# A change to a kernel

A Trainium2 kernel in raw Bass for eight cores. Each change is traced through the code before it is run; then its result is given, and at the end why.

## The inputs

From the reference program:

~~~python
kernel_name = 'mk_adaln_d1_jaxref_1024_99edf8'
def setup_inputs(seed: int = 0):
    np.random.seed(seed)
    _w = jnp.asarray
    def _L0_attn_setup():
        import jax, jax.numpy as jnp
        import numpy as np
        DIM, HEADS, HEAD_DIM, FEAT, WS = (1024, 8, 128, 64, 7)
        B, N = (2, 4096)
        key = jax.random.key(seed)
        k0, k1, k2, k3, k4 = jax.random.split(key, 5)
        x = jax.random.normal(k0, (B, N, DIM), jnp.float32)
        w_qkv = jax.random.normal(k1, (DIM, 3 * DIM), jnp.float32) / np.sqrt(DIM)
        proj = jnp.linalg.qr(jax.random.normal(k2, (HEAD_DIM, FEAT), jnp.float32))[0]
        w_out = jax.random.normal(k3, (DIM, DIM), jnp.float32) / np.sqrt(DIM)
        b_out = jax.random.normal(k4, (DIM,), jnp.float32) * 0.01
        return {'x': x, 'w_qkv': w_qkv, 'proj': proj, 'w_out': w_out, 'b_out': b_out}
    _L0_attn_in = _L0_attn_setup()
    def _L0_ffn_setup():
        import jax, jax.numpy as jnp
        import numpy as np
        EPS = 1e-12
        def rms_norm(t, gamma):
            n = jnp.maximum(jnp.linalg.norm(t, axis=-1, keepdims=True), EPS)
            scale = jnp.sqrt(jnp.asarray(t.shape[-1], t.dtype))
            return t / n * scale * gamma
        key = jax.random.key(seed)
        ks = jax.random.split(key, 4)
        b, s, d = (4, 4096, 1024)
        e, t = (8, 512)
        hidden = 4 * d
        return {'x': jax.random.normal(ks[0], (b, s, d), dtype=jnp.float32), 'gamma_x': jnp.ones((d,), dtype=jnp.float32), 'gamma_slot': jnp.ones((d,), dtype=jnp.float32), 'slot_embeds': jax.random.normal(ks[1], (e, t, d), dtype=jnp.float32), 'w1': jax.random.normal(ks[2], (d, hidden), dtype=jnp.float32) * (1.0 / np.sqrt(d)), 'w2': jax.random.normal(ks[3], (hidden, d), dtype=jnp.float32) * (1.0 / np.sqrt(hidden))}
    _L0_ffn_in = _L0_ffn_setup()
    _L0_c = _w((lambda *s: np.random.randn(*s).astype(np.float32) * 0.05)(8, 1024))
    _L0_wmod = _w((lambda *s: np.random.randn(*s).astype(np.float32) * 0.05)(1024, 6 * 1024) * (1024 ** -0.5))
    _d = {
        "L0_attn_x": _L0_attn_in["x"],
        "L0_attn_w_qkv": _L0_attn_in["w_qkv"],
        "L0_attn_proj": _L0_attn_in["proj"],
        "L0_attn_w_out": _L0_attn_in["w_out"],
        "L0_attn_b_out": _L0_attn_in["b_out"],
        "L0_ffn_gamma_x": _L0_ffn_in["gamma_x"],
        "L0_ffn_gamma_slot": _L0_ffn_in["gamma_slot"],
        "L0_ffn_slot_embeds": _L0_ffn_in["slot_embeds"],
        "L0_ffn_w1": _L0_ffn_in["w1"],
        "L0_ffn_w2": _L0_ffn_in["w2"],
        "L0_c": _L0_c,
        "L0_wmod": _L0_wmod,
    }
    _x0 = _d["L0_attn_x"]
    _d["L0_attn_x"] = jax.random.normal(jax.random.fold_in(jax.random.key(seed), 1), (8, 2048, 1024), dtype=_x0.dtype)
    del _x0
    return _d
~~~

## The kernel

This version passes the check below. Parts that the changes do not touch are left out, as marked.

~~~python
import math
import numpy as np
import ml_dtypes
from contextlib import ExitStack
import concourse.bass as bass
import concourse.mybir as mybir
from concourse.bass_utils import run_bass_kernel_spmd
F32 = mybir.dt.float32
BF16 = mybir.dt.bfloat16
AF = mybir.ActivationFunctionType
ALU = mybir.AluOpType
AX = mybir.AxisListType
N = 2048
D = 1024
NT = N // 128
# ... lines 16 to 19 left out
S = 4096
SC = S // 128
# ... lines 22 to 66 left out
def build():
# ... lines 68 to 92 left out
    dr["L_sp"] = nc.dram_tensor("L_sp", [SC, 128, N], F32, kind="Internal").ap()
# ... lines 94 to 96 left out
    dr["pr_sp"] = nc.dram_tensor("pr_sp", [128, SC * D], BF16, kind="Internal").ap()
# ... lines 98 to 100 left out
    with g:
# ... lines 102 to 107 left out
        def sem(name):
            return g.enter_context(nc.semaphore(name))
# ... lines 110 to 116 left out
        rscale_all = sb("rscale_all", (128, SC), F32)
        ssq_se = sb("ssq_se", (128, SC), F32)
# ... lines 119 to 916 left out
                        phi_exp(s // 4 + 1, 2 * (s % 4) + 1)
                    if 1 <= s <= NA:
                        z_log(s - 1, 0)
                        z_inv(s - 1, 0)
                        z_log(s - 1, 1)
                        z_inv(s - 1, 1)
                    if 0 <= t1 < NT:
                        e.wait_ge(h_ok, t1 + 1)
                        e.activation(trash[:], h_t[t1 % 2], AF.Square, scale=1.0 / 32,
                                     accum_out=qh[:, t1:t1 + 1]).then_inc(sqh_ok, 1)
                    if t2 >= 0:
                        e.wait_ge(x_mm, X_NO[("t", t2)] + 1)
                        e.activation(xn_v[:, :, t2 * 128:(t2 + 1) * 128],
                                     bt2.rearrange("p (j n) -> p j n", n=128), AF.Copy
                                     ).then_inc(x_ev, 1)
                    if 1 <= s < 9:
                        e.wait_ge(sx_in, 16 * s)
                        e.activation(se_x, se_x, AF.Square, scale=1.0 / 32,
                                     accum_out=ssq_se[:, s - 1:s]).then_inc(se_sq, 1)
                    if s == 10:
                        e.wait_ge(se_mx, 1)
                        e.activation(ssq_se[:, 0:8], ssq_se[:, 0:8], AF.Ln, scale=2.0 ** 40
                                     ).then_inc(se_ln, 1)
                        e.wait_ge(se_ln, 1)
                        e.activation(rscale_all[:, 0:8], ssq_se[:, 0:8], AF.Exp, scale=-0.5,
                                     bias=l20_col[:, 0:1]).then_inc(rs_ok, 1)
        g_front.close()
        reg_f = sb("reg_f", (128, 16 * D), BF16)
        reg_a = sb("reg_a", (128, 16 * D), BF16)
        reg_s = sb("reg_s", (128, 2 * DJ * 512), BF16)
        reg_e = sb("reg_e", (128, 2 * N), BF16)
        m_run = sb("m_run", (128, N), F32)
        rm_rep = sb("rm_rep", (128, N), F32)
        nmx = sb("nmx", (128, SC), F32)
        zsum = sb("zsum", (128, SC), F32)
        rz = sb("rz", (128, NT), F32)
        rm_col = sb("rm_col", (128, NT), F32)
        bank = [ps("bank%d" % i, (128, 512), F32) for i in range(8)]
        se_g = [reg_h[:, i * 4096:(i + 1) * 4096] for i in range(2)]
        l_sb = [reg_h[:, 8192 + i * 4096:8192 + (i + 1) * 4096].bitcast(F32) for i in range(2)]
        a_sm = [reg_e[:, i * N:(i + 1) * N] for i in range(2)]
        a_tm = [reg_a[:, i * 8192:(i + 1) * 8192] for i in range(2)]
        sl = [reg_s[:, i * 4096:(i + 1) * 4096] for i in range(2)]
        p_t = [bank[4 + i][:, 0:512].bitcast(BF16) for i in range(2)]
        def w1_at(hc, j):
            r = reg_f if hc < 16 else xn_fm
            c = (hc % 16) * 1024 + j * 128
            return r[:, c:c + 128]
        w2_home = [a_tm[0], a_tm[1], xn_tm[:, 0:8192], xn_tm[:, 8192:16384]]
        def w2_at(hc, half):
            c = (hc % 8) * 1024 + half * 512
            return w2_home[hc // 8][:, c:c + 512]
        def proc_at(sc, half):
            r = reg_f if sc < 16 else xn_fm
            c = (sc % 16) * 1024 + half * 512
            return r[:, c:c + 512]
        p_stage = [reg_e[:, i * 1024:(i + 1) * 1024] for i in range(4)]
        l_ring = ([reg_e[:, 0:4096].bitcast(F32), m_run[:, 0:2048]]
                  + [xn_tm[:, i * 4096:(i + 1) * 4096].bitcast(F32) for i in range(4)]
                  + [reg_a[:, i * 4096:(i + 1) * 4096].bitcast(F32) for i in range(2)])
        w_blk = [reg_s[:, 0:8192], reg_h[:, 0:8192], reg_h[:, 8192:16384]]
        x2_t = [reg_a[:, 8192 + i * 2048:8192 + (i + 1) * 2048].bitcast(F32) for i in range(2)]
        o_t = [reg_a[:, 12288 + i * 2048:12288 + (i + 1) * 2048].bitcast(F32) for i in range(2)]
        z_sl = sb("z_sl", (128, CB), F32)
        gb_rep = sb("gb_rep", (128, D), F32)
        zg_t = reg_a[:, 8192:9216].bitcast(F32)
        gb_w = reg_a[:, 8192:16384]
        gb_silu = reg_s[:, 4096:5120]
        se_st = [rm_rep[:, i * D:(i + 1) * D] for i in range(2)]
        st_in = [sem("st_in%d" % i) for i in range(2)]
        gbw_in = sem("gbw_in")
        gbs_ok = sem("gbs_ok")
        gb_mm = sem("gb_mm")
        gb_ok = sem("gb_ok")
        l_mm = sem("l_mm")
        l_cp = sem("l_cp")
        l_out = [sem("l_out%d" % i) for i in range(2)]
        nm_ok = sem("nm_ok")
        m_ok = sem("m_ok")
        ex_ok = sem("ex_ok")
# ... lines 997 to 1002 stand in the diff
        sl_in = [sem("sl_in%d" % i) for i in range(2)]
        w1_in = [sem("w1_in%d" % i) for i in range(4)]
        w2_in = [sem("w2_in%d" % i) for i in range(4)]
        h_mm = sem("h_mm")
        h_act = sem("h_act")
        p_mm = sem("p_mm")
        p_ev = sem("p_ev")
        pr_out = [sem("pr_out%d" % i) for i in range(4)]
        pr_in = [sem("pr_in%d" % i) for i in range(3)]
        rt_mm = sem("rt_mm")
        rd_ok = sem("rd_ok")
        rb_mm = sem("rb_mm")
        rb_ev = sem("rb_ev")
        lb_in = [sem("lb_in%d" % i) for i in range(8)]
        sub_ok = sem("sub_ok")
        w_ok = sem("w_ok")
        zs_ok = sem("zs_ok")
        z_mm = sem("z_mm")
        rz_ok = sem("rz_ok")
        o_mm = sem("o_mm")
        o_ev = sem("o_ev")
# ... lines 1024 to 1029 stand in the diff
            return n % 2 if n < 4 else 2 + (n - 4) % 6
        def ring_use(n):
            return n // 2 if n < 4 else (n - 4) // 6
        with nc.Block("moe") as blk:
            @blk.sync
            def _(e):
                def load_slots(i):
                    if i >= 10:
# ... lines 1038 to 1043 stand in the diff
                    e.wait_ge(l_cp, 4 * i + 4)
# ... lines 1045 to 1050 stand in the diff
                        e.dma_start(dr["sl_sp"][gq], sl[gq % 2]).then_inc(sl_out[gq % 2], 16)
                e.wait_ge(l_mm, 4 * SC)
                e.wait_ge(w1_cv, 128)
                for k in range(2):
                    e.dma_start(xn_fm[:, k * 8192:(k + 1) * 8192],
                                dr["w1_bf"][:, (k + 2) * 8192:(k + 3) * 8192]
                                ).then_inc(w1_in[k + 2], 16)
                e.wait_ge(w2_cv, 256)
                e.wait_ge(d_mm, 56)
                e.dma_start(w2_home[0], dr["w2_bf"][:, 0:8192]).then_inc(w2_in[0], 16)
                e.wait_ge(d_mm, 64)
                for k in range(1, 4):
                    e.dma_start(w2_home[k], dr["w2_bf"][:, k * 8192:(k + 1) * 8192]
                                ).then_inc(w2_in[k], 16)
                for i in range(2):
                    e.wait_ge(sl_out[i], 16 * 3)
                for k in range(8):
                    if k >= 1 and k + 1 < 8:
                        e.wait_ge(h_mm, HC * k)
                        e.dma_start(sl[(k + 1) % 2], dr["sl_sp"][GO[k + 1]]
                                    ).then_inc(sl_in[(k + 1) % 2], 16)
                    if k == 7:
                        for i in range(4):
                            e.wait_ge(pr_out[i], 16 * 7)
                        e.wait_ge(h_mm, HC * 7 + 16)
                        e.dma_start(reg_f[:], dr["pr_sp"][:, 0:16 * D]).then_inc(pr_in[0], 16)
                        e.wait_ge(h_mm, HC * 8)
                        e.dma_start(xn_fm[:, 0:4 * D], dr["pr_sp"][:, 16 * D:20 * D]
                                    ).then_inc(pr_in[1], 16)
                        e.dma_start(xn_fm[:, 8 * D:16 * D], dr["pr_sp"][:, 24 * D:32 * D]
                                    ).then_inc(pr_in[2], 16)
                    else:
                        for st in range(4):
                            t = 4 * k + st
                            e.wait_ge(p_ev, 2 * t + 2)
                            c = slot_of(k, st) * D
                            e.dma_start(dr["pr_sp"][:, c:c + D], p_stage[st]
                                        ).then_inc(pr_out[st], 16)
                e.wait_ge(p_mm, SC)
                for n in range(4, 4 * CNB):
                    if n >= 10:
                        e.wait_ge(w_ok, n - 5)
                    b, c = n // 4, n % 4
                    e.dma_start(l_ring[ring_at(n)].rearrange("p (s t) -> p s t", t=CB),
                                dr["L_sp"][8 * c:8 * c + 8, :, b * CB:(b + 1) * CB]
                                .rearrange("s p t -> p s t")).then_inc(lb_in[ring_at(n)], 16)
                for half in range(2):
                    e.wait_ge(o_ev, NT + half)
                    e.dma_start(dr["out"][(NT - 1) * 128:NT * 128, half * 512:(half + 1) * 512],
                                o_t[(NT - 1) % 2][:, half * 512:(half + 1) * 512]
                                ).then_inc(last_out, 16)
                e.wait_ge(last_out, 32)
            @blk.gpsimd
            def _(e):
                def cast_w(n):
                    c = (n % 16) * 2048
                    if n < 8:
                        e.dma_start(reg_f[:, c:c + 2048], dr["w1"][:, c:c + 2048]
                                    ).then_inc(w1_in[n // 4], 16)
                    elif n < 16:
                        e.dma_start(dr["w1_bf"][:, c:c + 2048], dr["w1"][:, c:c + 2048]
                                    ).then_inc(w1_cv, 16)
                    else:
                        e.dma_start(dr["w2_bf"][:, c:c + 2048], dr["w2"][:, c:c + 2048]
                                    ).then_inc(w2_cv, 16)
                e.dma_start(gb_w[:, 0:4096], dr["wmod"][5, 0]).then_inc(gbw_in, 16)
                e.dma_start(gb_w[:, 4096:8192], dr["wmod"][5, 1]).then_inc(gbw_in, 16)
                for i in range(SC):
                    e.wait_ge(l_mm, 4 * i + 4)
                    if i % 4 == 3 and i // 4 + 2 < 8:
                        g_ = i // 4 + 2
                        e.dma_start(se_g[g_ % 2], dr["se_t"][g_]).then_inc(se_in[g_ % 2], 16)
                    if 4 <= i < 12:
                        cast_w(i - 4)
                    elif 12 <= i < 20:
                        cast_w(2 * i - 16)
                        cast_w(2 * i - 15)
                    elif 20 <= i < 28:
                        cast_w(i + 4)
                e.wait_ge(rt_mm, 4)
                for i in range(2):
                    e.wait_ge(l_out[i], 16 * (SC // 2))
                for i in range(4):
                    e.wait_ge(pr_out[i], 16 * 7)
                for n in range(4):
                    if n >= 2:
                        e.wait_ge(w_ok, n - 1)
                    e.dma_start(l_ring[n % 2].rearrange("p (s t) -> p s t", t=CB),
                                dr["L_sp"][8 * n:8 * n + 8, :, 0:CB]
                                .rearrange("s p t -> p s t")).then_inc(lb_in[n % 2], 16)
                e.wait_ge(p_mm, SC)
                for i in range(NT):
                    if i >= 2:
                        e.wait_ge(o_ev, i - 1)
                    e.dma_start(x2_t[i % 2], dr["x2_sp"][i * 128:(i + 1) * 128, :]
                                ).then_inc(x2_in[i % 2], 16)
                    if i >= 1:
                        e.wait_ge(o_ev, i)
                        e.dma_start(dr["out"][(i - 1) * 128:i * 128, :], o_t[(i - 1) % 2]
                                    ).then_inc(o_out[(i - 1) % 2], 16)
                for i in range(2):
                    e.wait_ge(o_out[i], 16 * (NT // 2 - i))
            @blk.tensor
            def _(e):
                def logits(i):
                    for nb in range(4):
                        if i >= 1:
                            e.wait_ge(l_cp, 4 * (i - 1) + nb + 1)
                        for j in range(DJ):
                            if i % 4 == 0 and nb == 0:
                                e.wait_ge(se_fold, 8 * (i // 4) + j + 1)
                            c = j * 512 + (i % 4) * 128
                            mm = e.matmul(bank[nb][:, 0:512], se_g[(i // 4) % 2][:, c:c + 128],
                                          xn_fm[:, j * N + nb * 512:j * N + (nb + 1) * 512],
                                          start=(j == 0), stop=(j == DJ - 1))
# ... lines 1166 to 1174 stand in the diff
                                             a_sm[i % 2][:, nt * 128:(nt + 1) * 128], ident_bf[:])
                        tr.then_inc(t_mm, 1)
# ... lines 1177 to 1183 stand in the diff
                        e.wait_ge(gb_ok, n + 1)
                    for nt in range(NT):
                        mm = e.matmul(bank[6 + n % 2][:, 0:512],
                                      xn_tm[:, nt * D + dt * 128:nt * D + (dt + 1) * 128],
                                      a_tm[q % 2][:, nt * 512:(nt + 1) * 512],
                                      start=(nt == 0), stop=(nt == NT - 1))
                    mm.then_inc(d_mm, 1)
                def hidden(k, hc):
                    u = HC * k + hc
                    if k == 0 and hc % 8 == 0:
                        e.wait_ge(w1_in[hc // 8], 64 if hc < 16 else 16)
                    if hc == 0 and k >= 2:
                        e.wait_ge(sl_in[k % 2], 16 * (k // 2))
                    if hc == 0 and k < 2:
                        e.wait_ge(d_ev, 56 + 8 * k)
                    if u < 4:
                        e.wait_ge(l_cp, 4 * SC - 3 + u)
                    else:
                        e.wait_ge(h_act, u - 3)
                    for j in range(DJ):
                        mm = e.matmul(bank[u % 4][:, 0:512], w1_at(hc, j),
                                      sl[k % 2][:, j * 512:(j + 1) * 512],
                                      start=(j == 0), stop=(j == DJ - 1))
                    mm.then_inc(h_mm, 1)
                def expert_out(k, st):
                    t = 4 * k + st
                    if t == 4:
                        e.wait_ge(rb_ev, 4)
# ... lines 1212 to 1218 stand in the diff
                        if st == 0:
                            e.wait_ge(h_act, HC * k + hc + 1)
                        if t == 0 and hc % 8 == 0:
                            e.wait_ge(w2_in[hc // 8], 16)
                        for half in range(2):
                            mm = e.matmul(bank[4 + 2 * (t % 2) + half][:, 0:512],
                                          reg_h[:, hc * 512 + st * 128:hc * 512 + (st + 1) * 128],
                                          w2_at(hc, half), start=(hc == 0), stop=(hc == HC - 1))
                    mm.then_inc(p_mm, 1)
                def max_transpose():
                    e.wait_ge(p_ev, 8)
                    for q in range(4):
                        for t4 in range(4):
                            c = (q * 4 + t4) * 128
                            tr = e.transpose(bank[4 + q][:, t4 * 128:(t4 + 1) * 128],
                                             m_run[:, c:c + 128], ident_f32[:])
                        tr.then_inc(rt_mm, 1)
                def max_spread():
                    for q in range(4):
                        e.wait_ge(rd_ok, q + 1)
                        mm = e.matmul(bank[4 + q][:, 0:512], ones_f32[:, 0:128],
                                      rm_rep[:, q * 512:(q + 1) * 512], start=True, stop=True)
                        mm.then_inc(rb_mm, 1)
                def combine(i):
                    b, ti = i // 2, i % 2
                    if i == 0:
                        for q in range(3):
                            e.wait_ge(pr_in[q], 16)
                    if i >= 3:
                        e.wait_ge(o_ev, i - 2)
                    elif i == 2:
                        e.wait_ge(p_ev, 2 * 31)
                    if i == NT - 1:
                        for half in range(2):
                            for m, s in enumerate(CORD):
                                mm = e.matmul(bank[2 * (i % 3) + half][:, 0:512],
                                              w_blk[b % 3][:, s * CB + ti * 128:
                                                           s * CB + (ti + 1) * 128],
                                              proc_at(s, half), start=(m == 0),
                                              stop=(m == SC - 1))
                            mm.then_inc(o_mm, 1)
                        return
                    for m, s in enumerate(CORD):
                        if ti == 0 and s % 8 == 0:
                            e.wait_ge(w_ok, 4 * b + s // 8 + 1)
                        if i == 0 and m == SC - 4:
                            e.wait_ge(p_ev, 2 * SC)
                        for half in range(2):
                            mm = e.matmul(bank[2 * (i % 3) + half][:, 0:512],
                                          w_blk[b % 3][:, s * CB + ti * 128:s * CB + (ti + 1) * 128],
                                          proc_at(s, half), start=(m == 0), stop=(m == SC - 1))
                    mm.then_inc(o_mm, 1)
                def denom(b):
                    e.wait_ge(zs_ok, b + 1)
                    if b >= 1:
                        e.wait_ge(rz_ok, b)
                    for ti in range(2):
                        mm = e.matmul(bank[6][:, ti:ti + 1], z_sl[:, ti * 128:(ti + 1) * 128],
                                      ones_f32[:, 0:1], start=True, stop=True)
                    mm.then_inc(z_mm, 1)
                def gate_rows():
                    e.wait_ge(gbw_in, 32)
                    e.wait_ge(gbs_ok, 1)
                    for h in range(2):
                        for kk in range(DJ):
                            c = h * 4096 + kk * 512
                            mm = e.matmul(bank[6 + h][:, 0:512],
                                          gb_silu[:, kk * 128:(kk + 1) * 128],
                                          gb_w[:, c:c + 512],
                                          start=(kk == 0), stop=(kk == DJ - 1))
                        mm.then_inc(gb_mm, 1)
                for i in range(SC):
                    logits(i)
                    if i == 4:
                        gate_rows()
                    if i >= 1:
                        to_tokens(i - 1)
                    if i >= 5:
                        dispatch(2 * (i - 5))
                        dispatch(2 * (i - 5) + 1)
                dispatch(54)
                dispatch(55)
                to_tokens(SC - 1)
                for hc in range(4):
                    hidden(0, hc)
                for n in range(56, 64):
                    dispatch(n)
                for hc in range(4, HC):
                    hidden(0, hc)
                for st in range(4):
                    expert_out(0, st)
                for k in range(1, 8):
                    for hc in range(HC):
                        hidden(k, hc)
                        if k == 1 and hc == 7:
                            max_transpose()
                        if k == 1 and hc == 23:
                            max_spread()
                    for st in range(4):
                        expert_out(k, st)
                for b in range(CNB):
                    combine(2 * b)
                    denom(b)
                    combine(2 * b + 1)
            @blk.vector
            def _(e):
                def fold_se(g_):
                    e.wait_ge(se_in[g_ % 2], 16 * (g_ // 2 + 1))
                    for j in range(DJ):
                        e.tensor_scalar(se_g[g_ % 2][:, j * 512:(j + 1) * 512],
                                        se_g[g_ % 2][:, j * 512:(j + 1) * 512],
                                        gprod_col[:, j:j + 1], None, ALU.mult).then_inc(se_fold, 1)
                def neg_max(i):
                    e.wait_ge(l_cp, 4 * i + 4)
                    e.tensor_reduce(nmx[:, i:i + 1], l_sb[i % 2], AX.X, ALU.max, negate=True
                                    ).then_inc(nm_ok, 1)
                def keep_max(i):
                    if i == 0:
                        e.tensor_copy(m_run[:], l_sb[0]).then_inc(m_ok, 1)
                    else:
                        e.tensor_tensor(m_run[:], m_run[:], l_sb[i % 2], ALU.max).then_inc(m_ok, 1)
                def normalize(i):
                    e.wait_ge(ex_ok, i + 1)
                    e.reciprocal(zsum[:, i:i + 1], zsum[:, i:i + 1])
                    e.drain()
                    e.tensor_scalar(a_sm[i % 2], a_sm[i % 2], zsum[:, i:i + 1], None, ALU.mult
                                    ).then_inc(nrm_ok, 1)
                def ev_tokens(i):
# ... lines 1347 to 1354 stand in the diff
                            p_t[pk].rearrange("p (n s) -> p n s", s=128)).then_inc(t_ev, 1)
                def ev_slots(n):
                    q, dt = n // 8, n % 8
                    e.wait_ge(d_mm, n + 1)
                    if dt == 0 and q >= 2:
                        e.wait_ge(sl_out[q % 2], 16 * (q // 2))
                    e.tensor_scalar(sl[q % 2][:, dt * 512:(dt + 1) * 512], bank[6 + n % 2][:, 0:512],
                                    gx_col[:, dt:dt + 1], None, ALU.mult).then_inc(d_ev, 1)
                def ev_expert(k, st):
                    t = 4 * k + st
                    e.wait_ge(p_mm, t + 1)
                    if k < 7 and k >= 1:
                        e.wait_ge(pr_out[st], 16 * k)
                    for half in range(2):
                        dst = (p_stage[st][:, half * 512:(half + 1) * 512] if k < 7
                               else proc_at(slot_of(k, st), half))
                        e.tensor_tensor(dst, bank[4 + 2 * (t % 2) + half][:, 0:512],
                                        gb_rep[:, half * 512:(half + 1) * 512], ALU.mult
                                        ).then_inc(p_ev, 1)
                def shift(n):
                    b = n // 4
                    e.wait_ge(lb_in[ring_at(n)], 16 * (ring_use(n) + 1))
                    lv = l_ring[ring_at(n)].rearrange("p (s t) -> p s t", t=CB)
                    e.tensor_tensor(lv, lv, rm_rep[:, b * CB:(b + 1) * CB].unsqueeze(1)
                                    .broadcast_to([128, 8, CB]), ALU.subtract).then_inc(sub_ok, 1)
                def denom_sum(b):
                    e.wait_ge(w_ok, 4 * b + 4)
                    if b >= 1:
                        e.wait_ge(z_mm, b)
                    e.tensor_reduce(z_sl[:], w_blk[b % 3].rearrange("p (s t) -> p t s", t=CB),
                                    AX.X, ALU.add).then_inc(zs_ok, 1)
                def denom_rcp(b):
                    e.wait_ge(z_mm, b + 1)
                    e.reciprocal(rz[:, 2 * b:2 * b + 2], bank[6][:, 0:2]).then_inc(rz_ok, 1)
                    e.drain()
                def ev_out(i):
                    e.wait_ge(o_mm, i + 1)
                    e.wait_ge(x2_in[i % 2], 16 * (i // 2 + 1))
                    if i >= 2:
                        e.wait_ge(o_out[i % 2], 16 * (i // 2))
                    for half in range(2):
                        if i == NT - 1 and half == 1:
                            e.wait_ge(o_mm, NT + 1)
                        ev = e.scalar_tensor_tensor(
                            o_t[i % 2][:, half * 512:(half + 1) * 512],
                            bank[2 * (i % 3) + half][:, 0:512], rz[:, i:i + 1],
                            x2_t[i % 2][:, half * 512:(half + 1) * 512], ALU.mult, ALU.add)
                        if half == 1 or i == NT - 1:
                            ev.then_inc(o_ev, 1)
                def gate(h):
                    gm = zg_t[:]
                    gh = gb_rep[:, h * 512:(h + 1) * 512]
                    e.wait_ge(gb_mm, 2)
                    e.tensor_scalar(gm, bank[6 + h][:, 0:512], -1.0, None, ALU.mult)
                    e.drain()
                    e.scalar_tensor_tensor(gm, gm, 0.25, bank[6 + h][:, 0:512], ALU.max, ALU.max)
                    e.drain()
                    e.scalar_tensor_tensor(gh, bank[6 + h][:, 0:512], 0.0, gm,
                                           ALU.is_ge, ALU.mult)
                    e.drain()
                    e.scalar_tensor_tensor(gh, gh, 2.0, gm, ALU.mult, ALU.subtract
                                           ).then_inc(gb_ok, 1)
                def floor_ssq(q):
                    e.wait_ge(se_sq, 4 * q + 4)
                    e.tensor_scalar(ssq_se[:, 4 * q:4 * q + 4], ssq_se[:, 4 * q:4 * q + 4],
                                    QTINY, None, ALU.max).then_inc(se_mx, 1)
                e.tensor_copy(gb_silu.rearrange("p (k o) -> p k o", o=128),
                              silu_bf[:].unsqueeze(2).broadcast_to([128, DJ, 128])
                              ).then_inc(gbs_ok, 1)
                for i in range(SC):
                    neg_max(i)
                    if i >= 1:
                        ev_tokens(i - 1)
                    keep_max(i)
                    normalize(i)
                    if i >= 5:
                        ev_slots(2 * (i - 5))
                        ev_slots(2 * (i - 5) + 1)
                    if i == 4:
                        gate(0)
                        e.drain()
                        gate(1)
                        e.drain()
                    if i % 4 == 2 and i // 4 + 1 < 8:
                        fold_se(i // 4 + 1)
                    if i % 4 == 3 and i // 4 + 2 < 8:
                        floor_ssq(i // 4 + 2)
                ev_slots(54)
                ev_slots(55)
                ev_tokens(SC - 1)
                for n in range(56, 64):
                    ev_slots(n)
                for st in range(4):
                    ev_expert(0, st)
                for q in range(4):
                    e.wait_ge(rt_mm, q + 1)
                    e.tensor_reduce(rm_col[:, 4 * q:4 * q + 4],
                                    bank[4 + q][:, 0:512].rearrange("p (t s) -> p t s", s=128),
                                    AX.X, ALU.max)
                e.drain()
                for nt in range(NT):
                    dg = e.tensor_scalar(rm_rep[:, nt * 128:(nt + 1) * 128], ident_f32[:],
                                         rm_col[:, nt:nt + 1], None, ALU.mult)
                    if nt % 4 == 3:
                        dg.then_inc(rd_ok, 1)
                for q in range(4):
                    e.wait_ge(rb_mm, q + 1)
                    e.tensor_copy(rm_rep[:, q * 512:(q + 1) * 512], bank[4 + q][:, 0:512]
                                  ).then_inc(rb_ev, 1)
                for k in range(1, 7):
                    for st in range(4):
                        ev_expert(k, st)
                e.drain()
                shift(0)
                shift(1)
                ev_expert(7, 0)
                shift(2)
                shift(3)
                ev_expert(7, 1)
                ev_expert(7, 2)
                denom_sum(0)
                ev_expert(7, 3)
                for b in range(CNB):
                    if b + 1 < CNB:
                        for c in range(4):
                            shift(4 * (b + 1) + c)
                    denom_rcp(b)
                    ev_out(2 * b)
                    if b + 1 < CNB:
                        denom_sum(b + 1)
                    ev_out(2 * b + 1)
            @blk.scalar
            def _(e):
                def copy_logits(i):
                    if i >= 2:
                        e.wait_ge(l_out[i % 2], 16 * (i // 2))
                        e.wait_ge(m_ok, i - 1)
                    for nb in range(4):
                        e.wait_ge(l_mm, 4 * i + nb + 1)
                        e.activation(l_sb[i % 2][:, nb * 512:(nb + 1) * 512], bank[nb][:, 0:512],
                                     AF.Copy, scale=rscale_all[:, i:i + 1]).then_inc(l_cp, 1)
# ... lines 1496 to 1502 stand in the diff
                    e.wait_ge(st_in[i % 2], 16 * ((i - 8) // 2 + 1))
                    e.activation(se_st[i % 2], se_st[i % 2], AF.Square, scale=1.0 / 32,
                                 accum_out=ssq_se[:, i:i + 1]).then_inc(se_sq, 1)
                def slot_roots(q):
                    c = ssq_se[:, 4 * q:4 * q + 4]
                    e.wait_ge(se_mx, q)
                    e.activation(c, c, AF.Ln, scale=2.0 ** 40).then_inc(se_ln, 1)
                    e.wait_ge(se_ln, q)
                    e.activation(rscale_all[:, 4 * q:4 * q + 4], c, AF.Exp, scale=-0.5,
                                 bias=l20_col[:, 0:1]).then_inc(rs_ok, 1)
                for i in range(SC):
                    if i % 4 == 0:
                        e.wait_ge(rs_ok, max(1, i // 4))
                    copy_logits(i)
                    exp_logits(i)
                    if i + 8 < SC:
                        square_slots(i + 8)
                    if i % 4 == 3 and i // 4 + 2 < 8:
                        slot_roots(i // 4 + 2)
                e.preload_act_table_set("gelu_and_others")
                for k in range(8):
                    for hc in range(HC):
                        u = HC * k + hc
                        if k == 0 and hc == 16:
                            e.wait_ge(m_ok, SC)
                            for i in range(2):
                                e.wait_ge(l_out[i], 16 * (SC // 2))
                        e.wait_ge(h_mm, u + 1)
                        e.activation(reg_h[:, hc * 512:(hc + 1) * 512], bank[u % 4][:, 0:512],
                                     AF.Gelu).then_inc(h_act, 1)
                e.preload_act_table_set("natural_log_exp_and_others")
                for n in range(4 * CNB):
                    b, c = n // 4, n % 4
                    e.wait_ge(sub_ok, n + 1)
                    if c == 0 and b in (1, 2):
                        e.wait_ge(p_mm, SC)
                    if c == 0 and b >= 3:
                        e.wait_ge(o_mm, 2 * (b - 2))
                        e.wait_ge(zs_ok, b - 2)
                    e.activation(w_blk[b % 3][:, c * 2048:(c + 1) * 2048], l_ring[ring_at(n)],
                                 AF.Exp).then_inc(w_ok, 1)
    return nc
_CACHE = {}
def _consts():
    ident = np.eye(128)
    ones = np.ones((128, 128))
    jl = np.arange(128)[:, None]
    nl = np.arange(QT)[None, :]
    masks = [np.abs(jl + ks(i) - nl - qs(i)) <= 3 for i in (0, 1, NA - 1)]
    return {
        "ident_bf": ident.astype(BF), "ident_f32": ident.astype(np.float32),
        "ones_bf": ones.astype(BF), "ones_f32": ones.astype(np.float32),
        "mask": np.concatenate(masks, axis=1).astype(np.float32),
    }
def make_in_maps(inputs):
    x = np.ascontiguousarray(np.asarray(inputs["L0_attn_x"], np.float32))
    c = np.asarray(inputs["L0_c"], np.float32)
    w_qkv = np.asarray(inputs["L0_attn_w_qkv"], np.float32)
    def rows_first(w):
        return np.ascontiguousarray(
            np.asarray(w, np.float32).reshape(DJ, 128, D).transpose(1, 0, 2).reshape(128, DJ * D))
    def heads_first(w):
        return np.ascontiguousarray(
            w.reshape(DJ, 128, H, 128).transpose(3, 0, 2, 1).reshape(128, DJ * D))
    base = {
        "wv": rows_first(w_qkv[:, 2 * D:3 * D]),
        "wkT": heads_first(w_qkv[:, D:2 * D]),
        "wqT": heads_first(w_qkv[:, 0:D]),
        "proj": np.ascontiguousarray(inputs["L0_attn_proj"], dtype=np.float32),
        "w_out": rows_first(inputs["L0_attn_w_out"]),
        "b_out": np.tile(np.asarray(inputs["L0_attn_b_out"], np.float32).reshape(1, D), (128, 1)),
        "gx_col": np.ascontiguousarray(
            np.asarray(inputs["L0_ffn_gamma_x"], np.float32).reshape(DJ, 128).T),
        "gs_col": np.ascontiguousarray(
            np.asarray(inputs["L0_ffn_gamma_slot"], np.float32).reshape(DJ, 128).T),
        "slot_embeds": np.ascontiguousarray(
            np.asarray(inputs["L0_ffn_slot_embeds"], np.float32).reshape(S, D)),
        "se_t": np.ascontiguousarray(
            np.asarray(inputs["L0_ffn_slot_embeds"], np.float32).reshape(8, 512, DJ, 128)
            .transpose(0, 3, 2, 1).reshape(8, 128, DJ * 512)),
# ... lines 1583 to 1606 left out
~~~

## The check

Each version is built for the chip and then run in the instruction-level simulator with its race detector on. The run must end, and the outputs must be finite and agree with the reference within bounds. A version can fail by a data race, a semaphore race, a deadlock, NaN or inf, wrong values, a read of memory that it has not written, or a refusal by the build. The simulator fills memory that was never written with NaN and refuses most reads of bytes that still belong to an earlier tile.

## Change 1, to the kernel above

~~~diff
--- before.py
+++ after.py
@@ -997,6 +997,7 @@
         nrm_ok = sem("nrm_ok")
         t_mm = sem("t_mm")
         t_ev = sem("t_ev")
+        td_in = sem("td_in")
         d_mm = sem("d_mm")
         d_ev = sem("d_ev")
         sl_out = [sem("sl_out%d" % i) for i in range(2)]
@@ -1024,6 +1025,12 @@
         x2_in = [sem("x2_in%d" % i) for i in range(2)]
         o_out = [sem("o_out%d" % i) for i in range(2)]
         last_out = sem("last_out")
+        def by_dma(i):
+            return 4 <= i < SC - 1
+        def tm_count(i):
+            return sum(1 if by_dma(k) else 2 for k in range(i + 1))
+        def td_count(i):
+            return 128 * sum(1 for k in range(i + 1) if by_dma(k))
         def slot_of(k, st):
             return 4 * GO[k] + st
         def ring_at(n):
@@ -1038,6 +1045,16 @@
                         e.wait_ge(se_sq, i - 1)
                     e.dma_start(se_st[i % 2], dr["slot_embeds"][i * 128:(i + 1) * 128, :]
                                 ).then_inc(st_in[i % 2], 16)
+                def turn_tokens(i):
+                    q, s4 = i // 4, i % 4
+                    e.wait_ge(nrm_ok, i + 1)
+                    if s4 == 0 and q >= 2:
+                        e.wait_ge(d_mm, 8 * (q - 1))
+                    for nt in range(8, NT):
+                        c = nt * 512 + s4 * 128
+                        e.dma_start_transpose(a_tm[q % 2][:, c:c + 128],
+                                              a_sm[i % 2][:, nt * 128:(nt + 1) * 128]
+                                              ).then_inc(td_in, 16)
                 load_slots(8)
                 load_slots(9)
                 for i in range(SC):
@@ -1045,6 +1062,8 @@
                     e.dma_start(dr["L_sp"][i], l_sb[i % 2]).then_inc(l_out[i % 2], 16)
                     if 1 <= i and i + 9 < SC:
                         load_slots(i + 9)
+                    if i >= 1 and by_dma(i - 1):
+                        turn_tokens(i - 1)
                     if i >= 9 and (i - 9) % 4 == 0:
                         gq = (i - 9) // 4
                         e.wait_ge(d_ev, 8 * gq + 8)
@@ -1166,9 +1185,9 @@
                         mm.then_inc(l_mm, 1)
                 def to_tokens(i):
                     e.wait_ge(nrm_ok, i + 1)
-                    for pk in range(2):
+                    for pk in range(1 if by_dma(i) else 2):
                         if i >= 1:
-                            e.wait_ge(t_ev, 2 * (i - 1) + pk + 1)
+                            e.wait_ge(t_ev, tm_count(i - 1))
                         for t8 in range(8):
                             nt = pk * 8 + t8
                             tr = e.transpose(p_t[pk][:, t8 * 128:(t8 + 1) * 128],
@@ -1177,7 +1196,9 @@
                 def dispatch(n):
                     q, dt = n // 8, n % 8
                     if dt == 0:
-                        e.wait_ge(t_ev, 2 * (4 * q + 4))
+                        e.wait_ge(t_ev, tm_count(4 * q + 3))
+                        if td_count(4 * q + 3) > 0:
+                            e.wait_ge(td_in, td_count(4 * q + 3))
                     if n >= 2:
                         e.wait_ge(d_ev, n - 1)
                     else:
@@ -1212,7 +1233,7 @@
                     if t >= 2:
                         e.wait_ge(p_ev, 2 * (t - 1))
                     elif t == 0:
-                        e.wait_ge(t_ev, 2 * SC)
+                        e.wait_ge(t_ev, tm_count(SC - 1))
                     else:
                         e.wait_ge(d_ev, 64)
                     for hc in range(HC):
@@ -1347,8 +1368,8 @@
                     q, s4 = i // 4, i % 4
                     if s4 == 0 and q >= 2:
                         e.wait_ge(d_mm, 8 * (q - 1))
-                    for pk in range(2):
-                        e.wait_ge(t_mm, 2 * i + pk + 1)
+                    for pk in range(1 if by_dma(i) else 2):
+                        e.wait_ge(t_mm, (tm_count(i - 1) if i >= 1 else 0) + pk + 1)
                         e.tensor_copy(
                             a_tm[q % 2].rearrange("p (n s) -> p n s", s=512)
                             [:, pk * 8:(pk + 1) * 8, s4 * 128:(s4 + 1) * 128],
@@ -1496,7 +1517,9 @@
                 def exp_logits(i):
                     e.wait_ge(nm_ok, i + 1)
                     if i >= 2:
-                        e.wait_ge(t_mm, 2 * (i - 1))
+                        e.wait_ge(t_mm, tm_count(i - 2))
+                        if td_count(i - 2) > 0:
+                            e.wait_ge(td_in, td_count(i - 2))
                     e.activation(a_sm[i % 2], l_sb[i % 2], AF.Exp, bias=nmx[:, i:i + 1],
                                  accum_out=zsum[:, i:i + 1]).then_inc(ex_ok, 1)
                 def square_slots(i):
~~~

### Trace

1. The diff, in order.
- A new semaphore, `td_in`.
- The helpers `by_dma` (true for i = 4..30), `tm_count` and `td_count`.
- `turn_tokens(i)` on sync: eight DMA transposes for nt = 8..15, from `a_sm[i % 2]` into `a_tm[q % 2]`, each adding 16 to `td_in`.
- Its call at sync trip i, for block i-1.
- `to_tokens`: one pack for DMA blocks (bank 4 only), with a changed `t_ev` wait.
- `dispatch`: new `t_ev` count and a `td_in` wait.
- `expert_out`: new `t_ev` total.
- `ev_tokens`: one pack, with new `t_mm` counts.
- `exp_logits`: new `t_mm` count and a `td_in` wait.

2. Are the PE counts consistent? Blocks 0..3 give 2 each, 4..30 give 1 each and 31 gives 2: 8 + 27 + 2 = 37.
- At i = 4, `ev_tokens` waits for `t_mm` >= tm_count(3)+1 = 9, which is the ninth increment.
- At i = 17 it waits for 8+13+1 = 22.
- At i = 31 it waits for 36 and 37.
- `to_tokens(31)` waits for `t_ev` >= tm_count(30) = 35, so both banks have been emptied; `p_t[1]` was last read for block 3.
- `expert_out` at t = 0 waits for 37.

All of these agree with the increments.

3. Does every a_tm element still get a writer? The vector copy with pk = 0 writes n = 0..7, columns nt*512 + s4*128. The DMA writes nt = 8..15 at `c = nt * 512 + s4 * 128`, the same layout. Each 128 by 128 block is transposed as the PE did it. Block 30 is issued at sync trip 31, and block 31 takes both packs through the PE. Coverage is complete and the two writers touch disjoint columns.

4. Is the transpose operand legal? Source and destination are bf16 SBUF, 128 partitions, issued from SP. Column offsets are multiples of 128 elements, 256 bytes. The Trainium skill's DMA page asks for HWDGE, a 2-byte dtype, a partition count that is a multiple of 16, 32-byte alignment and an SBUF destination; all hold. It also warns against two transposing streams. The printed moe block has transposes only on the sync queue, and those on gpsimd are plain or casting copies. The omitted front block cannot be checked here. No refusal shows.

5. Does the DMA into `a_tm[1]` hit `gb_w`, which is reg_a[8192:16384]? turn_tokens(4) writes a_tm[1] columns from 4096 up, inside the second half of `gb_w`. It is issued at sync trip 5, after `e.wait_ge(l_cp, 4 * i + 4)` with 24. That value needs `l_mm` 24, which comes from logits(5), behind gate_rows() in PE order; matmuls complete in program order. The gate matmuls have therefore read `gb_w`. `zg_t` is in the first 1024 columns, away from the DMA's columns. Closed by the l_cp wait.

6. Reuse of a_tm by a later group: block 8 (q = 2, s4 = 0) waits for `d_mm` >= 8, the end of dispatch 0..7, which read a_tm[0]. Block 28 (q = 7) waits for 48. Blocks with s4 of 1..3 follow on the same sequencer, after that wait. Later loads of `w2_home[0]` and `[1]` wait for d_mm 56 and 64, after the dispatches concerned. This ordering is right provided that the `td_in` waits mean what they say.

7. Can the new waits deadlock? turn_tokens(8) at sync trip 9 needs nrm_ok 9 and d_mm 8; dispatch(7) is issued at PE step 8 and needs only blocks 0..3. exp_logits(9) needs turn_tokens(7), from sync trip 8. dispatch(8) at PE step 9 needs td_count(7) = 512, from blocks 4..7, all issued by trip 8. The store wait `e.wait_ge(d_ev, 8 * gq + 8)` at trip 9 needs dispatches up to 7, from step 8. `load_slots(i + 9)` needs squares issued at scalar step i-1. At the end, dispatch(56) needs 27*128 = 3456, and block 30 is issued at trip 31 after nrm_ok 31, which does not need it. No cycle appears.

8. Does `td_in` reaching td_count(i) mean that blocks 4..i have landed? Take scalar step 6: `exp_logits(6)` waits for td_in >= td_count(4) = 128, intended to mean that turn_tokens(4) has finished reading a_sm[0], before the activation overwrites it.

Can turn_tokens(5) be in flight by then? It is issued at sync trip 6, after l_cp 28 and nrm_ok 6. l_cp 28 comes from copy_logits(6), before exp_logits(6) on scalar. nrm_ok 6 comes from normalize(5), after exp_logits(5), whose wait has td_count(3) = 0 and so skips td_in. Nothing on sync waits for turn_tokens(4) to complete; sync goes from trip 5 to trip 6 with its eight transposes possibly outstanding. So up to sixteen DMAs can be adding to `td_in` while scalar waits for 128.

9. Does queue order rescue it? All sixteen are on the SP queue. The Trainium skill's DMA page says that completion is not FIFO per issuing engine, and that two DMAs in flight on one semaphore can fill each other's count; it asks for one semaphore per in-flight slot. Even partial increments from block 5, including the sequencer's immediate 16 - k, can make up 128 while a block 4 transpose is unfinished. Then Exp writes a_sm[0] under that read. Not closed.

10. Is this peculiar to trip 6? At a middle trip, i = 17: the wait is td_count(15) = 128*12 = 1536, while turn_tokens(16) may already be adding. dispatch(8), waiting for 512, can meet block 8's increments, since sync trip 9 needs d_mm 8, l_cp 40 and nrm_ok 9, none of which needs block 7's DMAs to have landed. Only dispatch(56), waiting for 3456, asks for the full total. The other DMA semaphores printed are split by slot, as in `l_out`, `st_in`, `sl_in` and `pr_out`, or are waited on at their total, as in `w1_cv` and `gbw_in`; `td_in` is neither.

11. Weighing. Counts, layout, operand rules and progress hold. The fault is the single running `td_in`: intermediate thresholds can be met by a later block's DMAs. The first place is exp_logits(6) at 128; the overwritten a_sm or stale a_tm would be its consequence. Since the unordered increments are structural on every schedule, a semaphore race is the expected report, ahead of a data race. What is left for a pass is a checker that takes one queue's DMAs as finishing in order.

Verdict before the run: it fails with a semaphore race (chance of passing: 14 in 100).

### Result

The version failed with a semaphore race.

~~~text
SemaphoreRace: Activation (I-14117) waits for semaphore $205 td_in >= 128, which can be met by SP (I-4008) (incremented it to 16), SP (I-4009) (incremented it to 32), SP (I-4010) (incremented it to 48), SP (I-4011) (incremented it to 64), SP (I-4012) (incremented it to 80), SP (I-4013) (incremented it to 96), SP (I-4014) (incremented it to 112), SP (I-4015) (incremented it to 128) and also by SP (I-4010) (incremented it to 48), SP (I-4011) (incremented it to 64), SP (I-4012) (incremented it to 80), SP (I-4013) (incremented it to 96), SP (I-4014) (incremented it to 112), SP (I-4015) (incremented it to 128), SP (I-4021) (incremented it to 144), SP (I-4022) (incremented it to 160): on hardware the wait may pass after either.
~~~

## Trying a fix

Steps 8 and 9 found this fault: the Activation wait for 128 is the one in `exp_logits(6)`, SP I-4008 to I-4015 are block 4's eight transposes, and I-4021 and I-4022 are two from block 5 that can replace I-4008 and I-4009. A repair must order each block's increments after the previous block's; one wait in `turn_tokens` also covers step 10's places.

~~~diff
--- before.py
+++ after.py
@@ -1051,4 +1051,6 @@
                     if s4 == 0 and q >= 2:
                         e.wait_ge(d_mm, 8 * (q - 1))
+                    if td_count(i - 1) > 0:
+                        e.wait_ge(td_in, td_count(i - 1))
                     for nt in range(8, NT):
                         c = nt * 512 + s4 * 128
~~~

Block i now adds to `td_in` only after all of td_count(i - 1) has arrived, so every later increment follows those counted by the waits in `exp_logits` and `dispatch`. The new wait depends only on transposes already issued by sync, so it closes no cycle. It needs no additional semaphore, which matters with indices already past 205. The remaining risk is a data race or wrong values hidden by the first report; the traced counts and reuse waits make that less likely. Chance of passing: 86 in 100.

The patched version passed the check.

The run confirms that with the added wait no race is reported and the outputs agree; the patched version was not run on a chip. The patch cures the fault but adds more order than needed: transposes of successive blocks no longer overlap, and sync's later DMAs wait too. Only `$205` is printed, so "indices already past 205", and that a further semaphore would matter, is a guess. The try's "must order each block's increments after the previous block's" is also too strong. One semaphore for each `a_sm` slot would do: block i + 2, the next on its slot, is issued only after `nrm_ok` shows that `exp_logits(i + 2)` has waited for block i. No other printed place needs mending.

## Why change 1 failed

The deciding rule is on the Trainium skill's DMA page: completion is not FIFO per issuing engine, so an intermediate total shared by DMAs in flight does not say whose data has landed. Before the change the same halves went through the PE and the vector copies, whose `t_mm` and `t_ev` increments come in program order. The page reports stale reads on trn2, in one test program, from two DMAs in flight on one semaphore, so results on a chip can be wrong.

The trace in hindsight. Steps 8 and 9 decided it, and they hold; the immediate 16 - k named in step 9 is 0 if a transpose runs on all 16 engines, and the argument does not need it. Step 10's last sentence is false as a list of the printed DMA semaphores: it misses `sx_in`, which the printed front lines wait for at the running count `16 * s`. The lines that add to `sx_in` are left out, so its order cannot be checked here. Recounted: tm_count(31) = 37, td_count(15) = 1536, td_count(7) = 512, and dispatch(56) asks for 27 × 128 = 3456.

The early fill of dispatch(8) in step 10 is not named by the message. The patched version lacks it: block 8 is issued only after sync has waited for td_count(7) = 512, the count that dispatch(8) asks for.

Step 4 left the unseen front block open. The patched version's pass supports the layout, operand and progress checks of steps 2 to 7 in the simulator, and settles nothing about the chip.

To carry over. When DMAs of successive blocks add to one semaphore and a consumer waits for an intermediate total, check whether the next block can be issued before the counted DMAs have all landed; if so, give each in-flight slot its own semaphore and show that its reuse follows the wait, or make the issuing engine wait for the earlier total before it issues the next block.
